# A change to a kernel

A Trainium2 kernel in Tile. Each change is traced through the code before it is run; then its result is given, and at the end why.

## The inputs

From the reference program:

~~~python
kernel_name = 'mk_flamingo_gated_d2_seqx_r4_b9f3e1'
~~~

The reference program's inputs, by name, type and shape:

~~~text
x: float32 [32, 112, 256]
ctx_512: float32 [32, 375, 128]
g_xattn: float32 [2]
g_ffn: float32 [2]
L0_xattn_Wq: float32 [256, 256]
L0_xattn_bq: float32 [256]
L0_xattn_Wk: float32 [128, 256]
L0_xattn_bk: float32 [256]
L0_xattn_Wv: float32 [128, 256]
L0_xattn_bv: float32 [256]
L0_xattn_Wo: float32 [256, 256]
L0_xattn_bo: float32 [256]
L0_ffn_wf: float32 [256, 256]
L0_ffn_uf: float32 [256, 256]
L0_ffn_bf: float32 [256]
L0_ffn_wi: float32 [256, 256]
L0_ffn_ui: float32 [256, 256]
L0_ffn_bi: float32 [256]
L0_ffn_wc: float32 [256, 256]
L0_ffn_uc: float32 [256, 256]
L0_ffn_bc: float32 [256]
L0_ffn_wo: float32 [256, 256]
L0_ffn_uo: float32 [256, 256]
L0_ffn_bo: float32 [256]
L0_ffn_in_c: float32 [256]
L1_xattn_Wq: float32 [256, 1024]
L1_xattn_Wk: float32 [128, 1024]
L1_xattn_Wv: float32 [128, 1024]
L1_xattn_Wo: float32 [1024, 256]
L1_xattn_bo: float32 [256]
L1_ffn_centroids: float32 [64, 256]
L1_ffn_expert_biases: float32 [64]
L1_ffn_Ws_up: float32 [256, 128]
L1_ffn_Ws_down: float32 [128, 256]
L1_ffn_W_up: float32 [64, 256, 128]
L1_ffn_W_down: float32 [64, 128, 256]
~~~

## The kernel

This version passes the check below. Parts that the changes do not touch are left out, as marked.

~~~python
from collections import deque
from contextlib import ExitStack
from functools import partial
from itertools import islice
import concourse.bass as bass
import concourse.tile as tile
from concourse import mybir
from concourse._compat import with_exitstack
from concourse.masks import make_identity
F32 = mybir.dt.float32
F32R = mybir.dt.float32r
BF = mybir.dt.bfloat16
I32 = mybir.dt.int32
AF = mybir.ActivationFunctionType
ALU = mybir.AluOpType
AX = mybir.AxisListType
ET = mybir.EngineType
PSUM = bass.MemoryType.PSUM
DRAM = bass.MemoryType.DRAM
B, S, D = 32, 112, 256
LKV, LKP, DC = 375, 376, 128
NH = 16
KC, NKC = 125, 3
G = 4
NG = B // G
GT = G * S
INNER = 1024
E, F, TOPK = 64, 128, 8
EPS = 1e-5
MAGIC = 0x5F3759DF
REPLACED = -3.0e38
XR, C_W, C_POS, C_TOK = 273, 256, 264, 272
NT = (B * S * TOPK - E) // 128 + E
NONE = float(1 << 20)
C_BQ, C_BK, C_BV, C_INC, C_BG = 0, 2, 4, 6, 8
R_BO0, R_BOF, R_BO1, R_EB, R_G = 0, 256, 512, 768, 832
NROW = 836
@with_exitstack
def flamingo_kernel(ctx: ExitStack, tc: tile.TileContext, a: dict, out: bass.AP):
    nc = tc.nc
    const = ctx.enter_context(tc.tile_pool(name="const", bufs=1))
    small = ctx.enter_context(tc.tile_pool(name="small", bufs=4))
    dram = ctx.enter_context(tc.tile_pool(name="dram", bufs=1, space=DRAM))
    ident = const.tile([128, 128], F32, tag="ident", name="ident")
    make_identity(nc, ident)
    cols = const.tile([128, 14], F32, tag="cols", name="cols")
    nc.sync.dma_start(cols, a["cols"])
    rows = const.tile([S, NROW], F32, tag="rows", name="rows")
    nc.scalar.dma_start(rows, a["rows"].partition_broadcast(S))
    tg = const.tile([S, 4], F32, tag="tg", name="tg")
    nc.scalar.activation(tg, rows[:, R_G : R_G + 4], AF.Tanh)
    xd = dram.tile([B, S, D], F32, tag="xd", name="xd")
    x2d = dram.tile([B, S, D], F32, tag="x2d", name="x2d")
    def inverse_std(var, n, tag):
        v = small.tile([S, n], F32, tag="rs_v", name=f"rs_v_{tag}")
        y = small.tile([S, n], F32, tag="rs_y", name=f"rs_y_{tag}")
        t = small.tile([S, n], F32, tag="rs_t", name=f"rs_t_{tag}")
# ... lines 58 to 63 left out
        for _ in range(3):
# ... lines 65 to 71 left out
    def at_once(steps):
        while True:
            try:
                next(steps)
            except StopIteration as e:
                return e.value
    def row_stats(x4, tag):
        mv = small.tile([S, G, 2], F32, tag="mv", name=f"mv_{tag}")
        for j in range(G):
            st = small.tile([S, 6], F32, tag="bn", name=f"bn_{tag}_{j}")
            nc.vector.bn_stats(st, x4[:, j, :])
            nc.vector.bn_aggr(mv[:, j, :], st)
            yield
        rstd = at_once(inverse_std(mv[:, :, 1], G, tag))
        yield
        return mv, rstd
    def split(hi, lo, src, scale=None):
        if scale is None:
            nc.scalar.copy(hi, src)
            nc.vector.tensor_tensor(lo, src, hi.bitcast(F32), ALU.subtract)
        else:
            nc.scalar.activation(hi, src, AF.Copy, scale=scale)
            nc.vector.scalar_tensor_tensor(lo, src, scale, hi.bitcast(F32), ALU.mult, ALU.subtract)
    class Fill:
        def __init__(self, *names):
            self.queues = {n: deque() for n in names}
            self.order = deque(names)
        def add(self, name, pieces):
            self.queues[name].append(pieces)
        def one(self, name):
            q = self.queues[name]
            while q:
                try:
                    next(q[0])
                    return True
                except StopIteration:
                    q.popleft()
            return False
        def step(self, n=1, name=None):
            for _ in range(n):
                if name:
                    self.one(name)
                    continue
                for _ in range(len(self.order)):
                    self.order.rotate(-1)
                    if self.one(self.order[-1]):
                        break
        def drain(self, name=None):
            names = [name] if name else self.order
            while any(self.queues[m] for m in names):
                for m in names:
                    self.one(m)
    def iota(t, pattern, up=0):
        nc.gpsimd.iota(t, pattern=pattern, base=0, channel_multiplier=up,
                       allow_small_or_imprecise_dtypes=True)
    cent = const.tile([128, 2, E], F32, tag="cent", name="cent")
    nc.scalar.dma_start(cent, a["centT"].rearrange("(c p) e -> p c e", p=128))
    line = const.tile([128, 128], F32, tag="line", name="line")
    iota(line, [[1, 128]])
    part = const.tile([128, 1], F32, tag="part", name="part")
    iota(part, [[0, 1]], 1)
    before = const.tile([S, S], BF, tag="before", name="before")
    nc.vector.tensor_scalar(before, line[:S, :S], part[:S], None, ALU.is_gt)
    ones = const.tile([128, 128], F32, tag="ones", name="ones")
    nc.vector.memset(ones, 1.0)
    onesb = const.tile([S, S], BF, tag="onesb", name="onesb")
    nc.vector.memset(onesb, 1.0)
    tok0 = const.tile([S, G], F32, tag="tok0", name="tok0")
    iota(tok0, [[S * TOPK, G]], TOPK)
    tri = const.tile([E, E], F32, tag="tri", name="tri")
    nc.vector.tensor_scalar(tri, line[:E, :E], part[:E], None, ALU.is_ge)
    xbuf = dram.tile([NT * 128, XR], F32, tag="xbuf", name="xbuf")
    ybuf = dram.tile([B * S * TOPK, D], F32, tag="ybuf", name="ybuf")
    xTd = dram.tile([NG, 128, 2, GT], F32, tag="xTd", name="xTd")
    ti = const.tile([E, NT], F32, tag="ti", name="ti")
    iota(ti, [[1, NT]])
    past = const.tile([E, NT], F32, tag="past", name="past")
    nc.vector.memset(past, 0.0)
    zero = const.tile([E, E], F32, tag="zero", name="zero")
    nc.vector.memset(zero, 0.0)
    routing = {"count": zero[:1], "blocks": zero[:1], "col": zero[:, :1], "off": zero[:1]}
    def scatter(group, *args, **kw):
        ins = nc.gpsimd.indirect_dma_start(*args, **kw).ins
        tc.declare_no_dep(ins, group=group, reason="each row is written once")
        tc.add_to_no_dep_group(group, ins)
    def route(g, x4, pool, psum):
        mv, rstd = yield from row_stats(x4, f"e{g}")
        row = pool.tile([S, G, XR], F32, tag="row", name=f"row_{g}", bufs=2)
        for j in range(G):
# ... lines 161 to 165 left out
        xT = pool.tile([128, 2, GT], F32, tag="xTe", name=f"xTe_{g}")
# ... lines 167 to 182 left out
        biased = pool.tile([S, G, E], F32, tag="biased", name=f"biased_{g}")
        rest = pool.tile([S, G, E], F32, tag="rest", name=f"rest_{g}")
        aff = pool.tile([S, G, E], F32, tag="aff", name=f"aff_{g}")
        mask = pool.tile([S, G, E], BF, tag="mask", name=f"mask_{g}")
# ... lines 187 to 191 left out
        for j in range(G):
            top = small.tile([S, TOPK], F32, tag="top", name=f"top_{g}_{j}")
# ... lines 194 to 199 left out
        count, blocks, col, off = (routing[n] for n in ("count", "blocks", "col", "off"))
        def line_tile(name, dtype=F32, shape=(1, E), bufs=1):
            return small.tile(list(shape), dtype, tag=name, name=f"{name}_{g}", bufs=bufs)
# ... lines 203 to 211 left out
        routing["blocks"] = line_tile("blocks", bufs=2)
        nc.vector.tensor_copy(routing["blocks"], up)
        yield
        nc.tensor.matmul(pc[:, 1, :1], routing["blocks"], ones[:1, :1], start=True, stop=True)
# ... lines 216 to 231 left out
        nc.vector.tensor_tensor(m3[:, 2], pc[:1, 3, :], routing["blocks"], ALU.subtract)
        nc.vector.scalar_tensor_tensor(m3[:, 2], m3[:, 2], 128.0, off, ALU.mult, ALU.subtract)
        has = line_tile("has")
        nc.vector.tensor_tensor(has, routing["blocks"], blocks, ALU.is_gt)
# ... lines 236 to 243 left out
        nc.tensor.matmul(pr, before, mask, start=False, stop=False, **kw)
# ... lines 245 to 250 left out
        rank = pool.tile([S, G, E], F32, tag="biased", name=f"rank_{g}")
# ... lines 252 to 255 left out
        slot = pool.tile([S, G, E], F32, tag="rest", name=f"slot_{g}")
# ... lines 257 to 267 left out
        w = pool.tile([S, G, TOPK], F32, tag="w", name=f"w_{g}")
        for j in range(G):
            for k in range(TOPK):
                junk = small.tile([S, E], F32, tag="junk", name=f"junk_{g}_{j}_{k}", bufs=2)
# ... lines 272 to 277 left out
        nc.scalar.activation(w, w, AF.Exp, scale=-1.0)
        nc.vector.tensor_scalar(w, w, 1.0, None, ALU.add)
        nc.vector.reciprocal(w, w)
        tot = small.tile([S, G], F32, tag="wtot", name=f"wtot_{g}")
        nc.vector.tensor_reduce(tot, w, AX.X, ALU.add)
        yield
        nc.vector.tensor_scalar(tot, tot, 1e-8, None, ALU.add)
        nc.vector.reciprocal(tot, tot)
        nc.vector.tensor_tensor(
            row[:, :, C_W : C_W + TOPK], w, tot.unsqueeze(2).to_broadcast([S, G, TOPK]), ALU.mult
        )
        pos = pool.tile([S, G, TOPK], I32, tag="pos", name=f"pos_{g}", bufs=2)
# ... lines 290 to 301 left out
    qkd = [dram.tile([4, 128, 2, G, DC], F32, tag=f"qkd{i}", name=f"qkd{i}") for i in range(2)]
    wvod = [dram.tile([128, NH, D], F32, tag=f"wvod{i}", name=f"wvod{i}") for i in range(2)]
    xTd0 = dram.tile([B, 128, 2, S], F32, tag="xTd0", name="xTd0")
    kd = [dram.tile([6, 2, 128, LKP], BF, tag=f"kd{i}", name=f"kd{i}") for i in range(2)]
    qd = [dram.tile([2, 6, 128, GT], BF, tag=f"qd{i}", name=f"qd{i}") for i in range(2)]
    RP = 96
    CH = (128, 128, LKV - 256)
    MANUAL = {ET.PE, ET.DVE, ET.Activation, ET.Pool}
    PM = 3
    STACK = 2
    def layer0(rp, ps_g):
        with ExitStack() as ph:
            wp = ph.enter_context(tc.tile_pool(name="w0", bufs=1))
            pool = ph.enter_context(tc.tile_pool(name="a0", bufs=2))
            ps_s = ph.enter_context(tc.tile_pool(name="ps_s0", bufs=2, space=PSUM))
            ps_t = ph.enter_context(tc.tile_pool(name="ps_t0", bufs=2, space=PSUM))
            ps_m = ph.enter_context(tc.tile_pool(name="ps_m0", bufs=2, space=PSUM))
            ps_u = ph.enter_context(tc.tile_pool(name="ps_u0", bufs=1, space=PSUM))
            order = ph.enter_context(ExitStack())
            order.enter_context(tc.manual_schedule(engines=MANUAL))
            def psum(shape, name, dtype=F32):
                return ps_m.tile(shape, dtype, tag="m", name=name)
            x4s = {}
            def load_x(g):
                x4s[g] = pool.tile([S, G, D], F32, tag="x4", name=f"x4_{g}", bufs=3)
                nc.sync.dma_start(x4s[g], a["x"][g * G : (g + 1) * G].rearrange("b s d -> s b d"))
            cTs = {}
            def load_context(b):
                raw = pool.tile([DC, LKP], F32, tag="raw", name=f"raw0_{b}", bufs=2)
                nc.sync.dma_start(raw, a["ctxT"][:, b, :])
                cT = [pool.tile([DC, LKP], F32R, tag=f"cT{i}", name=f"c0T{i}_{b}") for i in range(2)]
                nc.gpsimd.tensor_copy(cT[0], raw)
                nc.gpsimd.tensor_tensor(cT[1], raw, cT[0].bitcast(F32), ALU.subtract)
                cTs[b] = cT
            load_context(0)
            load_x(0)
            def weights(name, n, width, split_up, queue=nc.sync, pool=wp):
                raw = pool.tile([128, n, width], F32, tag=name, name=f"{name}_raw")
                queue.dma_start(raw, a[name].rearrange("(c p) m -> p c m", p=128))
                if not split_up:
                    return raw
                parts = [wp.tile([128, n, width], F32R, tag=f"{name}{i}", name=f"{name}_{i}") for i in range(2)]
                split(parts[0], parts[1], raw)
                return parts
# ... lines 346 to 354 left out
            hcols = rp.tile([128, 14], F32, tag="hcols", name="hcols")
            nc.vector.tensor_scalar(hcols, cols, 0.5, None, ALU.mult)
            qcols = wp.tile([128, 2], F32, tag="qcols", name="qcols")
            nc.vector.tensor_scalar(qcols, cols[:, C_BQ : C_BQ + 2], 0.25, None, ALU.mult)
            identb = wp.tile([S, S], BF, tag="identb", name="identb")
            nc.vector.tensor_copy(identb, ident[:S, :S])
            gbo = wp.tile([S, D], F32, tag="gbo0", name="gbo0")
            pb = psum([S, D], "pb")
            for c in range(2):
                bv = pool.tile([128, S], F32, tag="bv", name=f"bv{c}")
# ... lines 365 to 370 left out
            pad = wp.tile([128, XR], F32, tag="pad", name="pad")
            nc.vector.memset(pad, 0.0)
            nc.vector.memset(pad[:, C_TOK : C_TOK + 1], NONE)
            def clear(b):
                i0, i1 = b * NT // B, (b + 1) * NT // B
                tc.keep_in_program_order(
                    nc.sync.dma_start(
                        xbuf[i0 * 128 : i1 * 128].rearrange("(n p) r -> p n r", p=128),
                        pad.unsqueeze(1).to_broadcast([128, i1 - i0, XR]),
                    )
                )
            fill = Fill("keys", "recurrence", "queries", "fold")
            between = Fill("maxima", "parts", "rows", "steps")
            def betweens(n):
                for _ in range(n):
                    for name in between.order:
                        between.one(name)
            def normed(x, n, tag, xn):
                mv = small.tile([S, n, 2], F32, tag=f"mv{n}", name=f"mv_{tag}")
                st = small.tile([S, n, 6], F32, tag=f"bn{n}", name=f"bn_{tag}")
# ... lines 391 to 404 left out
            NK = 6
            kbufs = []
            for i in range(NK):
                t = wp.tile([RP + 3, 8, LKP], BF, tag=f"kstack{i}", name=f"kstack{i}")
# ... lines 409 to 411 left out
            def three(hi_mid_lo, src, bias, name, then=None):
# ... lines 413 to 415 left out
                def others():
                    rest = pool.tile([128, n], F32, tag=f"rest{n}", name=f"rest_{name}", bufs=1)
                    nc.vector.scalar_tensor_tensor(rest, src, bias, p[0], ALU.add, ALU.subtract)
                    yield
                    nc.vector.tensor_copy(p[1], rest)
                    yield
                    nc.vector.tensor_tensor(p[2], rest, p[1], ALU.subtract)
                    yield
                    if then:
                        then()
                between.add("parts", others())
            def stack_keys(b, half):
                t = kbufs[(2 * b + half) % NK]
                nc.sync.dma_start(
                    t[:RP].rearrange("p h n -> p (h n)"),
                    kd[b % 2][:, half].rearrange("s (d h) n -> s d (h n)", h=8),
                )
                kstacks[b, half] = t
            def stack_queries(b, half):
                t = pool.tile([RP + 3, 8, S], BF, tag="qstack", name=f"qstack_{b}_{half}", bufs=6)
                nc.sync.dma_start(
                    t[:RP],
                    qd[b // G % 2][half, :, :, b % G * S : (b % G + 1) * S].rearrange(
                        "s (d h) n -> (s d) h n", h=8
                    ),
                )
                qstacks[b, half] = t
            def keys_values(b):
                cT = cTs.pop(b)
                kp = pool.tile([128, 3, 2, LKP], BF, tag="kp", name=f"kp_{b}", bufs=1)
                def store():
                    for s0, n in ((0, 3), (3, 2), (5, 1)):
                        nc.sync.dma_start(
                            kd[b % 2][s0 : s0 + n].rearrange("s c p n -> p (s c) n"),
                            kp[:, :n].rearrange("p s c n -> p (s c) n"),
                        )
# ... lines 452 to 463 left out
                v_ = pool.tile([128, NKC, D], F32, tag="v", name=f"v_{b}", bufs=3)
# ... lines 465 to 477 left out
            def query_rows(g):
                xn = pool.tile([S, G, D], F32, tag="xn", name=f"xn0_{g}", bufs=1)
                x4 = x4s[g]
                yield from normed(lambda j: x4[:, j, :], G, f"q{g}", xn)
                xns[g] = xn
            def queries(g):
# ... lines 484 to 486 left out
                xT = pool.tile([128, 2, GT], F32, tag="xT", name=f"x0T_{g}", bufs=1)
# ... lines 488 to 496 left out
                qp = pool.tile([128, 2, 3, GT], BF, tag="qp", name=f"qp_{g}", bufs=1)
                def store(c):
                    for s0, n, i in ((0, 3, 0), (3, 2, 1), (5, 1, 2)):
                        nc.sync.dma_start(
                            qd[g % 2][c, s0 : s0 + n].rearrange("s p n -> p s n"),
                            qp[:, c, i].unsqueeze(1).to_broadcast([128, n, GT]),
                        )
# ... lines 504 to 515 left out
            state = wp.tile([128, 2, S], F32, tag="c0", name="c0")
# ... lines 517 to 523 left out
            def step_rows(t0):
                xn = pool.tile([S, 2, D], F32, tag="xnr", name=f"xnr_{t0}", bufs=2)
                x4 = x4s[t0 // G]
                yield from normed(lambda j: x4[:, (t0 + j) % G, :], 2, f"r{t0}", xn)
                rns[t0] = xn
            def recur(t0):
# ... lines 530 to 532 left out
                xT = rp.tile([128, 2, 2, S], F32, tag="xTr", name=f"xTr_{t0}", bufs=2)
# ... lines 534 to 543 left out
                def advance(gates, c, new):
                    nc.vector.scalar_tensor_tensor(
                        gates[:, 0, :], gates[:, 1, :], 1.0, gates[:, 0, :], ALU.add, ALU.mult
                    )
                    nc.vector.scalar_tensor_tensor(
                        gates[:, 2, :], gates[:, 2, :], 1.0, c, ALU.add, ALU.mult
                    )
                    nc.vector.scalar_tensor_tensor(
                        new, gates[:, 2, :], 0.5, gates[:, 0, :], ALU.mult, ALU.add
                    )
                pending = None
                for j in range(2):
                    t = t0 + j
                    c = rec["c"]
                    new = rp.tile([128, 2, S], F32, tag="c", name=f"c_{t}", bufs=2)
                    for m in range(2):
                        pg = ps_g.tile([128, 3, S], F32, tag="g", name=f"pg_{t}_{m}")
# ... lines 561 to 579 left out
                        gates = rp.tile([128, 3, S], F32, tag="gates", name=f"gates_{t}_{m}", bufs=2)
# ... lines 581 to 589 left out
            def fold():
                def load(name, hg, n):
                    t = pool.tile([128, 2, n], F32, tag=name, name=f"{name}_{hg}", bufs=1)
                    nc.sync.dma_start(
                        t, a[name].rearrange("(c p) m -> p c m", p=128)[:, 2 * hg : 2 * hg + 2]
                    )
                    return t
                for hg in range(4):
# ... lines 598 to 600 left out
                    for odd in range(2):
# ... lines 602 to 609 left out
                        f = [
                            pool.tile([128, 2, 2, DC], F32R, tag=f"fold{i}", name=f"fqk{i}_{hg}_{odd}", bufs=1)
# ... lines 612 to 622 left out
                        f = [
                            pool.tile([128, 2, D], F32R, tag=f"fold{i}", name=f"fvo{i}_{hg}_{odd}", bufs=1)
# ... lines 625 to 633 left out
            def scores(b, h):
                half = h // 8
                if h % 8 == 0:
                    nmaxs[b, half] = small.tile([S, 8], F32, tag="nmax", name=f"nmax0_{b}_{half}")
                ps = ps_s.tile([S, LKP], F32, tag="s", name=f"ps0_{b}_{h}")
                nc.tensor.matmul(
                    ps, qstacks[b, half][:RP, h % 8], kstacks[b, half][:RP, h % 8],
                    start=True, stop=True,
                )
                nc.vector.tensor_reduce(
                    nmaxs[b, half][:, h % 8 : h % 8 + 1], ps[:, :LKV], AX.X, ALU.max, negate=True
                )
            def maxima(b, half):
                nmax = nmaxs.pop((b, half))
                n3 = small.tile([S, 3, 8], BF, tag="n3", name=f"n3_{b}_{half}")
                rest = small.tile([S, 8], F32, tag="nrest", name=f"nrest_{b}_{half}")
                def parts():
                    nc.vector.tensor_copy(n3[:, 0], nmax)
                    yield
                    nc.vector.tensor_tensor(rest, nmax, n3[:, 0], ALU.subtract)
                    yield
                    nc.vector.tensor_copy(n3[:, 1], rest)
                    yield
                    nc.vector.tensor_tensor(n3[:, 2], rest, n3[:, 1], ALU.subtract)
                    yield
# ... lines 659 to 664 left out
                mT = pool.tile([24, S], BF, tag="mT", name=f"mT_{b}_{half}")
                nc.scalar.copy(mT, pm)
                nc.sync.dma_start(qstacks[b, half][RP:], mT)
            def exponentials(b, hq, kc):
# ... lines 669 to 671 left out
                pt = ps_t.tile([128, GT], F32, tag="t", name=f"pt0_{b}_{hq}_{kc}")
# ... lines 673 to 679 left out
                pT = pool.tile([128, GT], F32, tag="pT", name=f"pT_{b}_{hq}_{kc}", bufs=8)
                nc.scalar.activation(pT[:n], pt[:n], AF.Exp)
                pTs[b, hq, kc] = pT
                if kc == 1:
                    accs[b, hq] = pool.tile([128, GT], F32, tag="acc", name=f"acc_{b}_{hq}", bufs=5)
# ... lines 685 to 687 left out
            def attend(b, half, kc):
                if half == 0 and kc == 0:
                    pus[b] = ps_u.tile([128, 2, 2, S], F32, tag="u", name=f"pu0_{b}")
# ... lines 691 to 701 left out
            def finish(b):
                u = pool.tile([128, 4, S], F32, tag="usb", name=f"usb_{b}", bufs=1)
# ... lines 704 to 710 left out
                z = pool.tile([128, GT], F32, tag="z", name=f"z_{b}", bufs=1)
# ... lines 712 to 717 left out
                inv = small.tile([S, NH], F32, tag="inv", name=f"inv0_{b}")
# ... lines 719 to 727 left out
                o = pool.tile([S, 2, 4, 2, 16], F32, tag="o", name=f"o_{b}", bufs=1)
# ... lines 729 to 740 left out
                oT = pool.tile([128, 2, S], F32, tag="oT", name=f"oT_{b}", bufs=1)
# ... lines 742 to 752 left out
            def run(it):
                for _ in it:
                    between.drain("parts")
# ... lines 756 to 774 left out
            PLAN = ("queries", "keys", "queries", "keys", "keys", "keys")
# ... lines 776 to 836 left out
            def rest():
                fill.drain()
                run(last)
            return rest, rec
    def recurrence_output(g, pool, psum, w, x4):
        wot, cterm = w
        xT = pool.tile([128, G, 2, S], F32, tag="xn", name=f"xTo_{g}", bufs=1)
        nc.sync.dma_start(xT, xTd0[g * G : (g + 1) * G].rearrange("b p c s -> p b c s"))
        for j in range(G):
# ... lines 846 to 848 left out
            h = pool.tile([S, D], F32, tag="h0", name=f"h0_{g}_{j}", bufs=1)
# ... lines 850 to 855 left out
    def attention1(rest, rec, rec_pools):
        with ExitStack() as ph:
            wp = ph.enter_context(tc.tile_pool(name="wvo", bufs=1))
            wvo = [wp.tile([128, NH, D], F32R, tag=f"wvo{i}", name=f"wvo{i}") for i in range(2)]
            gbo = wp.tile([S, D], F32, tag="gbo", name="gbo")
            nc.vector.tensor_scalar(gbo, rows[:, R_BO1 : R_BO1 + D], tg[:, 1:2], None, ALU.mult)
            wot = wp.tile([128, 2, D], F32, tag="wot", name="wot")
            cterm = wp.tile([S, D], F32, tag="cterm", name="cterm")
            cpool = ph.enter_context(tc.tile_pool(name="c1", bufs=2))
            xgs, xTs, cts, qks, qs = {}, {}, {}, {}, {}
            def context(b):
                raw = cpool.tile([DC, LKP], F32, tag="rawT", name=f"rawT_{b}", bufs=1)
                nc.sync.dma_start(raw, a["ctxT"][:, b, :])
                rawn = cpool.tile([KC, NKC, DC], F32, tag="rawN", name=f"rawN_{b}", bufs=1)
                nc.sync.dma_start(rawn, a["ctx"][b].rearrange("(c p) d -> p c d", p=KC))
                cT = [cpool.tile([DC, LKP], F32R, tag=f"cT{i}", name=f"cT{i}_{b}", bufs=6) for i in range(2)]
                cN = [cpool.tile([KC, NKC, DC], F32R, tag=f"cN{i}", name=f"cN{i}_{b}", bufs=6) for i in range(2)]
                for t, r in ((cT, raw), (cN, rawn)):
                    nc.gpsimd.tensor_copy(t[0], r)
                    nc.gpsimd.tensor_tensor(t[1], r, t[0].bitcast(F32), ALU.subtract)
                cts[b] = (cT, cN)
            def load_x(g):
                xgs[g] = cpool.tile([S, G, D], F32, tag="xg", name=f"xg_{g}")
                nc.sync.dma_start(xgs[g], xd[g * G : (g + 1) * G].rearrange("b s d -> s b d"))
            def load_qk(k):
                qks[k] = [cpool.tile([128, 2, G, DC], F32R, tag=f"qk{i}", name=f"qk{i}_{k}") for i in range(2)]
                for i in range(2):
                    nc.sync.dma_start(qks[k][i].bitcast(F32), qkd[i][k % 4])
            context(0)
            load_x(0)
            uot = cpool.tile([128, 2, D], F32, tag="qk0", name="uot")
# ... lines 887 to 896 left out
            cfin = wp.tile([128, 2, S], F32, tag="cfin", name="cfin")
            nc.vector.tensor_copy(cfin, rec["c"])
            rec_pools.close()
            pool = ph.enter_context(tc.tile_pool(name="a1", bufs=2))
            rpool = ph.enter_context(tc.tile_pool(name="route", bufs=1))
            ps_s = ph.enter_context(tc.tile_pool(name="ps_s", bufs=3, space=PSUM))
            ps_t = ph.enter_context(tc.tile_pool(name="ps_t", bufs=2, space=PSUM))
            ps_m = ph.enter_context(tc.tile_pool(name="ps_m", bufs=1, space=PSUM))
            ps_o = ph.enter_context(tc.tile_pool(name="ps_o", bufs=1, space=PSUM))
            def psum_t(shape, name):
                return ps_t.tile(shape, F32, tag="t", name=name)
            fill = deque()
            def step(n=1):
                for _ in range(n):
                    while fill:
                        try:
                            next(fill[0])
                            break
                        except StopIteration:
                            fill.popleft()
            def prepare(g):
# ... lines 918 to 920 left out
                xn = pool.tile([S, G, D], F32, tag="xn", name=f"xn_{g}", bufs=1)
# ... lines 922 to 930 left out
                xT = [pool.tile([128, 2, GT], F32R, tag=f"xT{i}", name=f"xT{i}_{g}") for i in range(2)]
# ... lines 932 to 941 left out
            def queries(k, j):
                w, xT = qks[k], xTs[k // 4]
                pq = ps_m.tile([128, GT], F32, tag="m", name=f"pq_{k}_{j}")
# ... lines 945 to 951 left out
                q = [pool.tile([128, GT], F32R, tag=f"q{i}", name=f"q{i}_{k}_{j}", bufs=7) for i in range(2)]
# ... lines 953 to 955 left out
            class Item:
                def __init__(self, n):
                    self.n, self.k, self.b4 = n, n // 4, n % 4
                    self.g, self.hg = n // 16, n // 4 % 4
                    self.b = self.g * G + self.b4
                    self.p = pool.tile([S, G, LKP], F32, tag="p", name=f"p_{n}")
                    self.nmax = small.tile([S, 4], F32, tag="nmax", name=f"nmax_{n}")
                    self.tot = small.tile([S, 4], F32, tag="tot", name=f"tot_{n}")
                    self.inv = small.tile([S, 4], F32, tag="inv", name=f"inv_{n}")
                    self.pT = {}
                def scores(self, j):
                    cT, q = cts[self.b][0], qs[self.k, j]
                    ps = ps_s.tile([S, LKP], F32, tag="s", name=f"ps_{self.n}_{j}")
# ... lines 969 to 978 left out
                def normalise(self, j0):
                    js = slice(j0, j0 + 2)
                    nc.vector.reciprocal(self.inv[:, js], self.tot[:, js])
                    nc.vector.tensor_scalar(
                        self.p[:, j0, :LKV], self.p[:, j0, :LKV], self.inv[:, j0 : j0 + 1],
                        None, ALU.mult,
                    )
                    j1 = j0 + 1
                    nc.scalar.activation(
                        self.p[:, j1, :LKV], self.p[:, j1, :LKV], AF.Copy,
                        scale=self.inv[:, j1 : j1 + 1],
                    )
                def transpose(self, kc):
                    pt = psum_t([KC, GT], f"pt_{self.n}_{kc}")
                    for j in range(4):
                        nc.tensor.transpose(
                            pt[:, j * S : (j + 1) * S], self.p[:, j, kc * KC : (kc + 1) * KC],
                            ident[:S, :S],
                        )
                    pT = [pool.tile([KC, GT], F32R, tag=f"pT{i}", name=f"pT{i}_{self.n}_{kc}", bufs=4) for i in range(2)]
                    split(pT[0], pT[1], pt)
                    self.pT[kc] = pT
                def attend(self, kc):
                    if kc == 0:
                        self.pu = ps_m.tile([128, GT], F32, tag="m", name=f"pu_{self.n}")
                    cN, pT = cts[self.b][1], self.pT[kc]
                    for i, (u, v) in enumerate(((0, 0), (1, 0), (0, 1))):
                        nc.tensor.matmul(
                            self.pu, cN[u][:, kc, :], pT[v],
                            start=(kc == 0 and i == 0), stop=(kc == 2 and i == 2),
                        )
                    if kc == 2:
                        self.u = [pool.tile([128, GT], F32R, tag=f"u{i}", name=f"u{i}_{self.n}") for i in range(2)]
                        split(self.u[0], self.u[1], self.pu)
                def output(self):
                    if self.hg == 0 and self.b4 % 2 == 0:
                        po[self.b4 // 2] = ps_o.tile(
                            [S, 2, D], F32, tag=f"o{self.b4 // 2}", name=f"po_{self.n}"
                        )
                    o = po[self.b4 // 2][:, self.b4 % 2, :]
                    for i, (u, v) in enumerate(((0, 0), (0, 1), (1, 0))):
                        for j in range(4):
                            nc.tensor.matmul(
                                o, self.u[u][:, j * S : (j + 1) * S], wvo[v][:, 4 * self.hg + j, :],
                                start=(self.hg == 0 and self.b4 % 2 == 0 and i == 0 and j == 0),
                                stop=(self.hg == 3 and self.b4 % 2 == 1 and i == 2 and j == 3),
                                skip_group_check=True,
                            )
                    if self.hg == 3:
                        xb = xgs[self.g][:, self.b4, :]
                        nc.vector.scalar_tensor_tensor(xb, o, tg[:, 1:2], xb, ALU.mult, ALU.add)
                        if self.b4 == 3:
                            nc.sync.dma_start(
                                x2d[self.g * G : (self.g + 1) * G].rearrange("b s d -> s b d"),
                                xgs[self.g],
                            )
                            fill.append(route(self.g, xgs[self.g], rpool, psum_t))
# ... lines 1036 to 1048 left out
            N = 16 * NG
# ... lines 1050 to 1086 left out
            items[N - 1].output()
            while fill:
                step()
    def experts():
        with ExitStack() as ph:
            wp = ph.enter_context(tc.tile_pool(name="we", bufs=1))
            resident = ExitStack()
            w = resident.enter_context(tc.tile_pool(name="wres", bufs=1)).tile(
                [128, E, 512], F32, tag="w", name="w"
            )
# ... lines 1097 to 1099 left out
            sh = wp.tile([S, B, D], F32, tag="sh", name="sh")
            su = wp.tile([128, 2, F], F32, tag="su", name="su")
            nc.sync.dma_start(su, a["ws_up"].rearrange("(c p) f -> p c f", p=128))
            sdn = wp.tile([F, D], F32, tag="sdn", name="sdn")
            nc.sync.dma_start(sdn, a["ws_down"])
            k8 = wp.tile([128, TOPK], F32, tag="k8", name="k8")
            iota(k8, [[1, TOPK]])
            slot1 = wp.tile([128, NT], F32, tag="slot1", name="slot1")
            iota(slot1, [[128, NT]], 1)
            nc.vector.tensor_scalar(slot1, slot1, 1.0, None, ALU.add)
            wcol = wp.tile([1, NT], I32, tag="wcol", name="wcol")
            ps_t = ph.enter_context(tc.tile_pool(name="ps_te", bufs=2, space=PSUM))
            ps_u = ph.enter_context(tc.tile_pool(name="ps_u", bufs=3, space=PSUM))
            ps_y = ph.enter_context(tc.tile_pool(name="ps_y", bufs=3, space=PSUM))
            def shared(g, pool):
                xT = pool.tile([128, 2, GT], F32, tag="xTs", name=f"xTs_{g}")
                nc.sync.dma_start(xT, xTd[g])
                pu = ps_u.tile([F, GT], F32, tag="u", name=f"pus_{g}")
                for k in range(2):
                    nc.tensor.matmul(pu, su[:, k, :], xT[:, k, :], start=(k == 0), stop=(k == 1))
                h = pool.tile([F, GT], F32, tag="hs", name=f"hs_{g}")
                nc.scalar.activation(h, pu, AF.Silu)
                for j in range(G):
                    py = ps_y.tile([S, D], F32, tag="y", name=f"pys_{g}_{j}")
                    nc.tensor.matmul(py, h[:, j * S : (j + 1) * S], sdn, start=True, stop=True)
                    nc.vector.tensor_copy(sh[:, g * G + j, :], py)
            with tc.tile_pool(name="sh", bufs=2) as pool:
                for g in range(NG):
                    shared(g, pool)
            pe = ps_t.tile([1, NT], F32, tag="t", name="pe")
# ... lines 1130 to 1133 left out
            def column(i, engine):
                return nc.values_load(
                    wcol[:1, i : i + 1], engines=(engine,), min_val=0, max_val=(E - 1) * 512,
                    skip_runtime_bounds_check_because="6 bits times 512",
                )
            tiles = {}
            def load(i, pool):
                n = min(2, NT - i)
                xr = pool.tile([128, 2, XR], F32, tag="xr", name=f"xr_{i}", bufs=4)
                nc.sync.dma_start(
                    xr[:, :n], xbuf[i * 128 : (i + n) * 128].rearrange("(n p) r -> p n r", p=128)
                )
                for j in range(n):
                    tiles[i + j] = {"x": xr[:, j]}
            def transpose(i, pool):
                t = tiles[i]
                t["wu"] = pool.tile([128, 2, F], F32, tag="wu", name=f"wu_{i}")
                nc.scalar.copy(
                    t["wu"].rearrange("p c f -> p (c f)"),
                    wflat[:, bass.ds(column(i, ET.Activation), 2 * F)],
                )
                pt = ps_t.tile([128, 2, 128], F32, tag="t", name=f"pte_{i}")
                for c in range(2):
                    nc.tensor.transpose(pt[:, c, :], t["x"][:, c * 128 : (c + 1) * 128], ident)
                t["xT"] = pool.tile([128, 2, 128], F32, tag="xT", name=f"xT_{i}")
                nc.vector.tensor_copy(t["xT"], pt)
            def up(i, pool):
                t = tiles[i]
                xr = t["x"]
                pu = ps_u.tile([F, 128], F32, tag="u", name=f"pu_{i}")
                for c in range(2):
                    nc.tensor.matmul(
                        pu, t["wu"][:, c, :], t["xT"][:, c, :], start=(c == 0), stop=(c == 1)
                    )
                t["h"] = pool.tile([F, 128], F32, tag="h", name=f"h_{i}")
                nc.scalar.activation(t["h"], pu, AF.Silu)
                t["wd"] = pool.tile([128, 2], F32, tag="wd", name=f"wd_{i}", bufs=4)
                junk = pool.tile([128, 2, TOPK], F32, tag="junk", name=f"junk_{i}")
                for m, src in enumerate((xr[:, C_W : C_W + TOPK], k8)):
                    nc.vector.scalar_tensor_tensor(
                        junk[:, m], xr[:, C_POS : C_POS + TOPK], slot1[:, i : i + 1], src,
                        ALU.is_equal, ALU.mult, accum_out=t["wd"][:, m : m + 1],
                    )
                t["to"] = pool.tile([128, 1], I32, tag="to", name=f"to_{i}", bufs=8)
                nc.vector.tensor_scalar(
                    t["to"], t["wd"][:, 1:2], xr[:, C_TOK : C_TOK + 1], None, ALU.add
                )
            def down(i, pool):
                t = tiles.pop(i)
                py = ps_y.tile([128, D], F32, tag="y", name=f"py_{i}")
                nc.tensor.matmul(
                    py, t["h"], wflat[:, bass.ds(column(i, ET.PE) + 2 * F, D)], start=True, stop=True
                )
                y = pool.tile([128, D], F32, tag="y", name=f"y_{i}", bufs=8)
                if i % 3:
                    nc.scalar.activation(y, py, AF.Copy, scale=t["wd"][:, 0:1])
                else:
                    nc.vector.tensor_scalar(y, py, t["wd"][:, 0:1], None, ALU.mult)
                scatter(
                    "y", ybuf, bass.IndirectOffsetOnAxis(ap=t["to"], axis=0), y, None,
                    bounds_check=B * S * TOPK - 1, oob_is_err=False,
                )
            with tc.tile_pool(name="e", bufs=3) as pool:
                for i in range(0, 6, 2):
                    load(i, pool)
                transpose(0, pool)
                transpose(1, pool)
                up(0, pool)
                for i in range(NT):
                    if i % 2 == 0 and i + 6 < NT:
                        load(i + 6, pool)
                    if i + 2 < NT:
                        transpose(i + 2, pool)
                    if i + 1 < NT:
                        up(i + 1, pool)
                    down(i, pool)
            resident.close()
            with tc.tile_pool(name="ec", bufs=4) as pool:
                for b in range(B):
                    if b % G == 0:
                        g = b // G
                        x4 = pool.tile([S, G, D], F32, tag="x4", name=f"x4c_{g}", bufs=2)
                        nc.sync.dma_start(
                            x4, x2d[g * G : (g + 1) * G].rearrange("b s d -> s b d")
                        )
                    yb = pool.tile([S, TOPK, D], F32, tag="yb", name=f"yb_{b}")
                    (nc.sync if b % 2 else nc.scalar).dma_start(
                        yb,
                        ybuf[b * S * TOPK : (b + 1) * S * TOPK].rearrange("(s k) d -> s k d", k=TOPK),
                    )
                    yr = pool.tile([S, D], F32, tag="yr", name=f"yr_{b}", bufs=2)
                    nc.vector.tensor_reduce(yr, yb.rearrange("s k d -> s d k"), AX.X, ALU.add)
                    nc.vector.tensor_tensor(yr, yr, sh[:, b, :], ALU.add)
                    xb = x4[:, b % G, :]
                    nc.vector.scalar_tensor_tensor(xb, yr, tg[:, 3:4], xb, ALU.mult, ALU.add)
                    if b % G == G - 1:
                        nc.gpsimd.dma_start(
                            out[g * G : (g + 1) * G].rearrange("b s d -> s b d"), x4
                        )
    rec_pools = ExitStack()
    rp = rec_pools.enter_context(tc.tile_pool(name="rec", bufs=1, side="right"))
    ps_g = rec_pools.enter_context(tc.tile_pool(name="ps_g", bufs=1, space=PSUM, side="right"))
# ... lines 1236 to 1238 left out
def kernel(**inputs):
# ... lines 1240 to 1243 left out
    def col(*names):
        return [i[n].reshape(2, 128).T for n in names]
# ... lines 1246 to 1280 left out
    aps = {
        k[3:]: nc.dram_tensor(k, v.shape, mybir.dt.from_np(v.dtype), kind="ExternalInput").ap()
        for k, v in arrays.items()
    }
    out = nc.dram_tensor("out", (B, S, D), F32, kind="ExternalOutput").ap()
    with tile.TileContext(nc) as tc:
        flamingo_kernel(tc, aps, out)
    return run(nc, [arrays], core_ids=[0]).results[0]["out"]
~~~

## The check

Each version is built for the chip and then run in the instruction-level simulator with its race detector on. The run must end, and the outputs must be finite and agree with the reference within bounds. A version can fail by a data race, a semaphore race, a deadlock, NaN or inf, wrong values, a read of memory that it has not written, or a refusal by the build. The simulator fills memory that was never written with NaN and refuses most reads of bytes that still belong to an earlier tile. Tile gives a tile its slot at its first write; tiles of one tag take their slots in the order in which the code first writes them, while other ready work may be reordered; a deadlock over slots is found when the kernel is built. The race detector takes semaphore waits and drains, with what follows from them, as order. Queue order serves between TensorE's matmuls and transposes, except in the row-tile case below; on another engine it does not order a compute instruction's write after an earlier compute instruction's read, whatever the distance. It also counts as data races, when nothing orders them, two engines on one PSUM bank and 32-partition quadrant, reads included; two matmuls from different row tiles of one tiling mode into one bank and quadrant; and two Pool instructions in which different Q7 cores both read or both write the same 16 partitions, the cores being counted from each operand's start partition. A wait on an engine's compute instruction covers its earlier compute instructions. Most reads of SBUF or PSUM bytes last written under another tensor's name are refused, padding included.

## Change 1, to the kernel above

~~~diff
--- before.py
+++ after.py
@@ -153,7 +153,10 @@
     def scatter(group, *args, **kw):
         ins = nc.gpsimd.indirect_dma_start(*args, **kw).ins
         tc.declare_no_dep(ins, group=group, reason="each row is written once")
+        if group == "y":
+            tc.declare_no_dep(ins, group="sums", reason="rows of tokens whose tiles are done")
         tc.add_to_no_dep_group(group, ins)
+        return ins
     def route(g, x4, pool, psum):
         mv, rstd = yield from row_stats(x4, f"e{g}")
         row = pool.tile([S, G, XR], F32, tag="row", name=f"row_{g}", bufs=2)
@@ -283,8 +286,9 @@
         yield
         nc.vector.tensor_scalar(tot, tot, 1e-8, None, ALU.add)
         nc.vector.reciprocal(tot, tot)
-        nc.vector.tensor_tensor(
-            row[:, :, C_W : C_W + TOPK], w, tot.unsqueeze(2).to_broadcast([S, G, TOPK]), ALU.mult
+        nc.vector.scalar_tensor_tensor(
+            row[:, :, C_W : C_W + TOPK], w, tg[:, 3:4],
+            tot.unsqueeze(2).to_broadcast([S, G, TOPK]), ALU.mult, ALU.mult,
         )
         pos = pool.tile([S, G, TOPK], I32, tag="pos", name=f"pos_{g}", bufs=2)
         nc.vector.tensor_scalar(pos, row[:, :, C_POS : C_POS + TOPK], -1.0, None, ALU.add)
@@ -1087,21 +1091,15 @@
             items[N - 1].output()
             while fill:
                 step()
+    DONE = 2
     def experts():
         with ExitStack() as ph:
             wp = ph.enter_context(tc.tile_pool(name="we", bufs=1))
-            resident = ExitStack()
-            w = resident.enter_context(tc.tile_pool(name="wres", bufs=1)).tile(
-                [128, E, 512], F32, tag="w", name="w"
-            )
+            w = wp.tile([128, E, 512], F32, tag="w", name="w")
             for i in range(4):
                 nc.scalar.dma_start(w[:, i * 16 : (i + 1) * 16], a["w"][:, i * 16 : (i + 1) * 16])
             wflat = w.rearrange("p e f -> p (e f)")
             sh = wp.tile([S, B, D], F32, tag="sh", name="sh")
-            su = wp.tile([128, 2, F], F32, tag="su", name="su")
-            nc.sync.dma_start(su, a["ws_up"].rearrange("(c p) f -> p c f", p=128))
-            sdn = wp.tile([F, D], F32, tag="sdn", name="sdn")
-            nc.sync.dma_start(sdn, a["ws_down"])
             k8 = wp.tile([128, TOPK], F32, tag="k8", name="k8")
             iota(k8, [[1, TOPK]])
             slot1 = wp.tile([128, NT], F32, tag="slot1", name="slot1")
@@ -1124,6 +1122,10 @@
                     nc.tensor.matmul(py, h[:, j * S : (j + 1) * S], sdn, start=True, stop=True)
                     nc.vector.tensor_copy(sh[:, g * G + j, :], py)
             with tc.tile_pool(name="sh", bufs=2) as pool:
+                su = pool.tile([128, 2, F], F32, tag="su", name="su", bufs=1)
+                nc.sync.dma_start(su, a["ws_up"].rearrange("(c p) f -> p c f", p=128))
+                sdn = pool.tile([F, D], F32, tag="sdn", name="sdn", bufs=1)
+                nc.sync.dma_start(sdn, a["ws_down"])
                 for g in range(NG):
                     shared(g, pool)
             pe = ps_t.tile([1, NT], F32, tag="t", name="pe")
@@ -1138,13 +1140,31 @@
                 )
             tiles = {}
             def load(i, pool):
-                n = min(2, NT - i)
-                xr = pool.tile([128, 2, XR], F32, tag="xr", name=f"xr_{i}", bufs=4)
+                n = min(4, NT - i)
+                xr = pool.tile([128, 4, XR], F32, tag="xr", name=f"xr_{i}", bufs=2)
                 nc.sync.dma_start(
                     xr[:, :n], xbuf[i * 128 : (i + n) * 128].rearrange("(n p) r -> p n r", p=128)
                 )
+                both = pool.tile([128, 2, 4, TOPK], F32, tag="both", name=f"both_{i}", bufs=2)
+                wd = pool.tile([128, 2, 4], F32, tag="wd", name=f"wd_{i}")
+                to = pool.tile([128, 4], I32, tag="to", name=f"to_{i}", bufs=4)
+                nc.vector.tensor_tensor(
+                    both[:, 0, :n], xr[:, :n, C_POS : C_POS + TOPK],
+                    slot1[:, i : i + n].unsqueeze(2).to_broadcast([128, n, TOPK]), ALU.is_equal,
+                )
+                nc.vector.tensor_tensor(
+                    both[:, 1, :n], both[:, 0, :n],
+                    k8.unsqueeze(1).to_broadcast([128, n, TOPK]), ALU.mult,
+                )
+                nc.vector.tensor_tensor(
+                    both[:, 0, :n], both[:, 0, :n], xr[:, :n, C_W : C_W + TOPK], ALU.mult
+                )
+                nc.vector.tensor_reduce(wd[:, :, :n], both[:, :, :n], AX.X, ALU.add)
+                nc.vector.tensor_tensor(to[:, :n], wd[:, 1, :n], xr[:, :n, C_TOK], ALU.add)
                 for j in range(n):
-                    tiles[i + j] = {"x": xr[:, j]}
+                    tiles[i + j] = {
+                        "x": xr[:, j], "w": wd[:, 0, j : j + 1], "to": to[:, j : j + 1]
+                    }
             def transpose(i, pool):
                 t = tiles[i]
                 t["wu"] = pool.tile([128, 2, F], F32, tag="wu", name=f"wu_{i}")
@@ -1159,7 +1179,6 @@
                 nc.vector.tensor_copy(t["xT"], pt)
             def up(i, pool):
                 t = tiles[i]
-                xr = t["x"]
                 pu = ps_u.tile([F, 128], F32, tag="u", name=f"pu_{i}")
                 for c in range(2):
                     nc.tensor.matmul(
@@ -1167,69 +1186,86 @@
                     )
                 t["h"] = pool.tile([F, 128], F32, tag="h", name=f"h_{i}")
                 nc.scalar.activation(t["h"], pu, AF.Silu)
-                t["wd"] = pool.tile([128, 2], F32, tag="wd", name=f"wd_{i}", bufs=4)
-                junk = pool.tile([128, 2, TOPK], F32, tag="junk", name=f"junk_{i}")
-                for m, src in enumerate((xr[:, C_W : C_W + TOPK], k8)):
-                    nc.vector.scalar_tensor_tensor(
-                        junk[:, m], xr[:, C_POS : C_POS + TOPK], slot1[:, i : i + 1], src,
-                        ALU.is_equal, ALU.mult, accum_out=t["wd"][:, m : m + 1],
-                    )
-                t["to"] = pool.tile([128, 1], I32, tag="to", name=f"to_{i}", bufs=8)
-                nc.vector.tensor_scalar(
-                    t["to"], t["wd"][:, 1:2], xr[:, C_TOK : C_TOK + 1], None, ALU.add
-                )
             def down(i, pool):
                 t = tiles.pop(i)
                 py = ps_y.tile([128, D], F32, tag="y", name=f"py_{i}")
                 nc.tensor.matmul(
                     py, t["h"], wflat[:, bass.ds(column(i, ET.PE) + 2 * F, D)], start=True, stop=True
                 )
-                y = pool.tile([128, D], F32, tag="y", name=f"y_{i}", bufs=8)
+                y = pool.tile([128, D], F32, tag="y", name=f"y_{i}", bufs=5)
                 if i % 3:
-                    nc.scalar.activation(y, py, AF.Copy, scale=t["wd"][:, 0:1])
+                    nc.scalar.activation(y, py, AF.Copy, scale=t["w"])
                 else:
-                    nc.vector.tensor_scalar(y, py, t["wd"][:, 0:1], None, ALU.mult)
-                scatter(
+                    nc.vector.tensor_scalar(y, py, t["w"], None, ALU.mult)
+                stored[i] = scatter(
                     "y", ybuf, bass.IndirectOffsetOnAxis(ap=t["to"], axis=0), y, None,
                     bounds_check=B * S * TOPK - 1, oob_is_err=False,
                 )
+            stored = {}
+            def blocks(g):
+                return ((g + 1) * GT * TOPK - E) // 128 + E
+            def residual(g, pool):
+                x4 = pool.tile([S, G, D], F32, tag="four", name=f"x4c_{g}", bufs=2)
+                nc.sync.dma_start(x4, x2d[g * G : (g + 1) * G].rearrange("b s d -> s b d"))
+                yield
+                for j in range(G):
+                    s_ = sh[:, g * G + j, :]
+                    nc.vector.scalar_tensor_tensor(
+                        s_, s_, tg[:, 3:4], x4[:, j, :], ALU.mult, ALU.add
+                    )
+                    yield
+            def sums(b, pool):
+                rows_ = ybuf[b * S * TOPK : (b + 1) * S * TOPK].rearrange("(s k) d -> s k d", k=TOPK)
+                for k in range(0, TOPK, 4):
+                    y4 = pool.tile([S, 4, D], F32, tag="four", name=f"y4_{b}_{k}", bufs=2)
+                    ins = nc.sync.dma_start(y4, rows_[:, k : k + 4])
+                    tc.add_to_no_dep_group("sums", ins.ins)
+                    done = blocks(b // G)
+                    for i in range(done, max(stored) + 1):
+                        tc.declare_no_dep(ins.ins, stored[i], reason="rows of later tokens")
+                    for i in range(done - 8, done):
+                        tc.add_manual_dep(
+                            ins.ins, stored[i].name,
+                            mybir.DependencyInfo(
+                                mybir.DependencyClass.Sync, mybir.DependencyReason.DATA
+                            ),
+                            reason="the tiles of the tokens",
+                        )
+                    yield
+                    nc.vector.tensor_tensor(y4[:, :2], y4[:, :2], y4[:, 2:], ALU.add)
+                    yield
+                    nc.vector.tensor_tensor(y4[:, 0], y4[:, 0], y4[:, 1], ALU.add)
+                    nc.vector.tensor_tensor(sh[:, b, :], sh[:, b, :], y4[:, 0], ALU.add)
+                    yield
+                if b % G == G - 1:
+                    yield
+                    nc.sync.dma_start(
+                        out[b - G + 1 : b + 1].rearrange("b s d -> s b d"),
+                        sh[:, b - G + 1 : b + 1, :],
+                    )
             with tc.tile_pool(name="e", bufs=3) as pool:
-                for i in range(0, 6, 2):
+                fill = Fill("residual", "sums")
+                for g in range(NG):
+                    fill.add("residual", residual(g, pool))
+                for i in range(0, 8, 4):
                     load(i, pool)
                 transpose(0, pool)
                 transpose(1, pool)
                 up(0, pool)
                 for i in range(NT):
-                    if i % 2 == 0 and i + 6 < NT:
-                        load(i + 6, pool)
+                    if i % 4 == 0 and i + 8 < NT:
+                        load(i + 8, pool)
                     if i + 2 < NT:
                         transpose(i + 2, pool)
                     if i + 1 < NT:
                         up(i + 1, pool)
                     down(i, pool)
-            resident.close()
-            with tc.tile_pool(name="ec", bufs=4) as pool:
-                for b in range(B):
-                    if b % G == 0:
-                        g = b // G
-                        x4 = pool.tile([S, G, D], F32, tag="x4", name=f"x4c_{g}", bufs=2)
-                        nc.sync.dma_start(
-                            x4, x2d[g * G : (g + 1) * G].rearrange("b s d -> s b d")
-                        )
-                    yb = pool.tile([S, TOPK, D], F32, tag="yb", name=f"yb_{b}")
-                    (nc.sync if b % 2 else nc.scalar).dma_start(
-                        yb,
-                        ybuf[b * S * TOPK : (b + 1) * S * TOPK].rearrange("(s k) d -> s k d", k=TOPK),
-                    )
-                    yr = pool.tile([S, D], F32, tag="yr", name=f"yr_{b}", bufs=2)
-                    nc.vector.tensor_reduce(yr, yb.rearrange("s k d -> s d k"), AX.X, ALU.add)
-                    nc.vector.tensor_tensor(yr, yr, sh[:, b, :], ALU.add)
-                    xb = x4[:, b % G, :]
-                    nc.vector.scalar_tensor_tensor(xb, yr, tg[:, 3:4], xb, ALU.mult, ALU.add)
-                    if b % G == G - 1:
-                        nc.gpsimd.dma_start(
-                            out[g * G : (g + 1) * G].rearrange("b s d -> s b d"), x4
-                        )
+                    for g in range(NG):
+                        if i == min(blocks(g) + DONE, NT - 1):
+                            for b in range(g * G, g * G + G):
+                                fill.add("sums", sums(b, pool))
+                    fill.step()
+                fill.drain()
     rec_pools = ExitStack()
     rp = rec_pools.enter_context(tc.tile_pool(name="rec", bufs=1, side="right"))
     ps_g = rec_pools.enter_context(tc.tile_pool(name="ps_g", bufs=1, space=PSUM, side="right"))
~~~

### Trace

1. Hunks in order.
- `scatter`: "y" scatters also get `declare_no_dep(group="sums")`, and `ins` is returned. It touches `ybuf` ordering.
- `route`: the weight write into `row[:, :, C_W:C_W+8]` becomes a `scalar_tensor_tensor` with `tg[:, 3:4]` folded in.
- `experts`: `w` moves into pool `we` and stays resident; `su` and `sdn` move into pool `sh`; `DONE = 2` is added.
- `load`: four tiles per call, `xr` [128,4,273] with bufs=2; new `both` (bufs=2), `wd` (pool default 3) and `to` (bufs=4), written on VectorE.
- `up`: loses the `wd`, `junk` and `to` work.
- `down`: `y` bufs 8 to 5; `stored[i]` keeps each scatter.
- New `blocks`, `residual` and `sums`, sharing tag `four` (bufs=2); `out` is stored from `sh`.
- The main loop has a lookahead of 8 and `fill.step()`; pool `ec` is removed.

2. SBUF per partition, against about 208 KiB (212992 bytes) by the Trainium skill, "SBUF — State Buffer".
- NT = (28672 − 64)//128 + 64 = 223 + 64 = 287.
- `we`: `w` 131072, `sh` 32768, `k8` 32, `slot1` 1148, `wcol` 1148, sum 166168.
- `e`: `xr` 2×4368 = 8736, `both` 512, `wd` 96, `to` 64, `wu` 3072, `xT` 3072, `h` 1536, `y` 5120, `four` 2×4096 = 8192, sum 30400.
- `const`: 512+56+3344+16+512+512+4+224+512+224+16+256+1148+1148+256 = 8740.
- The total is 205308, leaving about 7.6 KB for `small` and padding.
- The printed `small` tags come to about 2.9 KB: `junk` 512, `blocks` 512, `has` 256, `mv`/`bn`/`rs` about 400, and `nmax`, `n3`, `nrest`, `inv`, `top` and others about 1200. Further `line_tile` calls are in left-out lines of `route`, so the sum cannot be finished.
- For comparison, the old `e` was `xr` 8736, `wu` 3072, `xT` 3072, `h` 1536, `wd` 32, `junk` 192, `to` 32 and `y` 8192, which is 24864, plus `su` and `sdn` 2048, giving 26912. Growth is about 3.5 KB. Space is tight, and an overflow is not shown.

3. The route hunk. The operands are `w` [112,4,8], the pointer scalar `tg[:, 3:4]`, and the broadcast `tot`. All are SBUF fp32 from partition 0, so the start partitions agree. `tg` is written at kernel start by the Tanh activation. The result is tg·w/tot, so Σy carries tg, and `residual` forms sh·tg + x. The final value is x + tg·(sh + Σ w·y), the old formula.

4. `load` arithmetic.
- `both[:,0]` is the match mask, `both[:,1]` is mask·k, and `both[:,0]` is then overwritten with mask·weight. The mask is read before that overwrite in code order, and Tile tracks the tile.
- The reduce gives `wd[:,0]` as the weight and `wd[:,1]` as k. `to` is k + token column.
- Pad rows hold pos 0 while `slot1` ≥ 1, so nothing matches. Their `to` is 2^20, above `bounds_check` 28671, and the row is skipped.
- The last call is `load(284)` with n = 3, issued at i = 276. Only `[:n]` is written and read.

5. Slots of `xr` (two).
- The preamble writes `xr_0` and `xr_4`. At i = 0, `load(8)` needs `xr_0`'s slot.
- The readers of `xr_0` are the VectorE ops of `load(0)` and transposes 0 to 3. Transposes 2 and 3 are issued later, at i = 0 and i = 1.
- `experts` shows no `manual_schedule`, so other ready work may be reordered around the waiting DMA.
- Do transposes 2 and 3 need anything first written after `xr_8`? `wu_2` and `xT_2` take third slots. `wu_3` and `xT_3` need `up(0)` finished, which needs only `xr_0` data. `pte_2` and `pte_3` need the `xT` copies. None of this depends on `xr_8`, so no cycle forms.
- `wd_8` takes the third slot. `wd_12` (i = 4) needs `down(0..3)`, issued earlier. `to_16` needs scatters 0 to 3, also earlier.
- `both_8` needs `both_0` released, which happens within `load(0)`.
- A middle trip has the same shape: `xr_{i+8}` waits on transposes i+2 and i+3.

6. Slots of `four`.
- Each residual takes 5 productive steps. With `sums` empty, one runs per trip, so 40 pieces finish by i = 39.
- blocks(0) = 3520//128 + 64 = 91, so the first sums join at i = 93. The two queues never interleave.
- Each generator finishes its reads of a tile before the next one allocates, so slots are released in code order.
- On `sh`, the order is the `shared` copy, then `residual`, then `sums`, then the store to `out`. All of it is on one tracked tile.

7. Timing of `sums`.
- blocks(g) = 91, 119, 147, 175, 203, 231, 259, 287. Groups join at 93, 121, …, 261, and at min(289, 286) = 286.
- A group takes 4×6 + 1 = 25 steps against 28 trips between groups. Group 6 runs from 261 to 285. Group 7 runs at 286 and in `drain`.
- For g = 7, `range(287, 287)` is empty and `stored[279..286]` exist. For g = 0, `stored[83..90]` exist by i = 93. No key is missing.

8. Ordering of `ybuf`, reads of group 0 against scatters 0 to 90.
- The load has Sync edges to scatters 83 to 90.
- The loop `range(done, max(stored)+1)` removes only edges to scatters 91 and later.
- Scatters 0 to 82 were issued while group "sums" was empty. Does a wait reach them if their ordinary edge were missing? By the Trainium skill, "DMA: Bandwidth & Descriptors", completion is not FIFO per issuing engine, so this step does not rest on issue order.
- Slot reuse gives a chain. `y_i` has 5 slots, so writing `y_i` waits for scatter i−5 to complete, and scatter i waits for `y_i`. Completion of scatter 86 implies 81, 76 and so on back. The five scatters 86 to 90 cover every residue mod 5, so all scatters before 91 are ordered by semaphore waits.

9. Loads against scatters from `done` onward.
- These pairs are left unordered on purpose, in both directions. They conflict only if a token of groups ≤ g lands in a tile ≥ blocks(g).
- The bound has the same form as NT, with (g+1)·3584 assignments. The sum over 64 experts of ceil(count/128) is at most (n − 64)//128 + 64 when every expert is used. With fewer experts in use it is no larger.
- The bound holds if tiles are handed out cumulatively, group by group. The printed `routing` state (`blocks`, `off`, `has = blocks_new > blocks`) carried across groups fits that. The deciding lines of `route` are left out.
- Under that allocation a later scatter writes only rows of later tokens, since `to` is unique per token and k. Tiles below blocks(g) may also hold later tokens, which step 8 orders anyway.
- Each of a token's 8 rows is written by one scatter, so the loads read written bytes.

10. Removed blocks. `resident.close()` and pool `ec` took with them only the slot handover from `w`. The old whole-`ybuf` wait is replaced by the edges of step 8. `su` and `sdn` are assigned in `experts` before `shared` is called, so the closure finds them. `stored` exists before the first `down`. The store to `out` moves to the sync queue, fp32 to fp32 with no cast. It has 112 partitions with 1 KiB runs and covers b = 0 to 31 in eight stores.

11. Weighing. No printed line leads to a certain fault. The riskiest new access is the `y4` load from `ybuf` while scatters are still running. It is closed by the `add_manual_dep` loop over `range(done - 8, done)`, the `y` bufs=5 chain, and the `blocks` bound. The remaining risks are the SBUF margin of step 2, which depends on unseen `small` tiles, and the unseen tile allocation in `route`. The version is expected to pass.

Verdict before the run: it passes the check (chance of passing: 62 in 100).

### Result

The version passed the check.

## Why change 1 passed

A near version failed with a data race:

~~~text
RaceCondition: Single-core race (core 0)
READ(ybuf_93) without proper synchronization with prior op WRITE(ybuf_93) that updates DMASW6_49 to 544, but this READ only waited on DMASW6_49 >= 528. Both are SDMA packets (numbered per (queue, engine) ring, over the whole run, in the order their producers registered them): prior is packet #270 on SWDGE queue 0 (qPoolDynamic) engine 2; current is packets on HWDGE queue of SP (qSPDynamicHW) engines 0,1,2,3,4,5,6,7,8,9,10,11,12,13,14,15 (#717 on engine 0): different DMA queues, and nothing but a waited semaphore orders packets across queues. Remedy: wait the earlier DMA's semaphore before issu [cut]
[cut]
~~~

From that version to this one:

~~~diff
--- before.py
+++ after.py
@@ -1221,6 +1221,15 @@
                     ins = nc.sync.dma_start(y4, rows_[:, k : k + 4])
                     tc.add_to_no_dep_group("sums", ins.ins)
-                    for i in range(blocks(b // G), max(stored) + 1):
+                    done = blocks(b // G)
+                    for i in range(done, max(stored) + 1):
                         tc.declare_no_dep(ins.ins, stored[i], reason="rows of later tokens")
+                    for i in range(done - 8, done):
+                        tc.add_manual_dep(
+                            ins.ins, stored[i].name,
+                            mybir.DependencyInfo(
+                                mybir.DependencyClass.Sync, mybir.DependencyReason.DATA
+                            ),
+                            reason="the tiles of the tokens",
+                        )
                     yield
                     nc.vector.tensor_tensor(y4[:, :2], y4[:, :2], y4[:, 2:], ALU.add)
~~~

The riskiest access is the `y4` load from `ybuf` in `sums`, issued on the sync queue while Pool-queue scatters are still writing `ybuf`. The message gives the rule: nothing but a waited semaphore orders packets across DMA queues. The Trainium skill, "DMA: Bandwidth & Descriptors", agrees: a DMA that reads what another wrote must first wait for that DMA's completion semaphore.

For each load, the near version removed the edges to scatters from `blocks(b // G)` on and added none to earlier ones. Its load waited `DMASW6_49 >= 528`, while the conflicting write raises that semaphore to 544, one completion of 16 later. The message names the tensor, `ybuf_93`, but not which scatter wrote it. Edges to scatters below `done` cleared the fault, so the write is one of those, which no wait of the load covered.

The loop `for i in range(done - 8, done)` adds Sync edges to `stored[i]`. Eight likely covers each of Tile's eight software-DMA semaphores once. Earlier scatters likely follow through `y` with `bufs=5`, since a slot is rewritten only after its scatter completes.

The old kernel read `ybuf` after all scatters, with no edge between its loads and the scatters removed. Later scatters stay unordered and are safe only if `route` hands out tiles group by group within `blocks(g)`. This run's routing respected that; other routings and the chip are not run.

The trace in hindsight. The forecast was right. Step 8 decided it, by resting on the manual Sync edges.

Step 2 is false in "others about 1200" and "about 2.9 KB". Those printed `small` tags sum to 1728 bytes with `mv4`, `mv2`, `bn4` and `bn2` counted, and all printed `small` tags to 3424, still under the about 7,500 left.

Step 7 is false in "Group 6 runs from 261 to 285". Its `out` store follows the last `yield` and is issued at i = 286.

Steps 2 and 9 rested on left-out lines of `route`, and step 8's mod-5 chain assumed a fixed slot rotation. The result settles the space and slot doubts, and the `blocks` bound for these inputs.

To carry over. When a change removes dependencies so that a load overlaps scatters into the same DRAM tensor, check that the load still has a waited edge, direct or chained, to every scatter whose rows it reads. Removing only the edges to later scatters did not leave every earlier one waited here.
